# A change to a kernel

A Trainium2 kernel in raw Bass. Each change is traced through the code before it is run; then its result is given, and at the end why.

## The inputs

The reference program's inputs, by name, type and shape:

~~~text
x: float32 [8, 256, 128, 128]
L0_conv_offset_w: float32 [8, 256, 3, 3]
L0_conv_offset_b: float32 [8]
L0_conv_mod_w: float32 [4, 256, 3, 3]
L0_conv_mod_b: float32 [4]
L0_conv_kv_w: float32 [512, 256, 1, 1]
L0_conv_kv_b: float32 [512]
L0_conv_out_w: float32 [256, 256, 1, 1]
L0_conv_out_b: float32 [256]
L1_conv_weight: float32 [256, 1]
L1_conv_bias: float32 [256, 1]
~~~

## The kernel

This version passes the check below. Parts that the changes do not touch are left out, as marked.

~~~python
from contextlib import ExitStack
import concourse.bass as bass
from concourse import mybir
ALU = mybir.AluOpType
ACT = mybir.ActivationFunctionType
AX_X = mybir.AxisListType.X
F32 = mybir.dt.float32
U32 = mybir.dt.uint32
P = 128
C, H, W = 256, 128, 128
PIX = H * W
CC = C // P
G = 4
CG = C // G
NTAP = 9
NO = 3 * G
NT = NTAP * NO
NA = C + NT
ROWS = 4
BP = ROWS * W
BLOCKS = H // ROWS
PAIRS = BLOCKS // 2
NJ = ROWS * G
PATCH = 4 * CG
ENT = 2 * CG
VROWS = H
VROW = G * W * ENT
IMG = VROWS * VROW
QR = 2 * ROWS
NQ = H // QR
NH = NJ // 2
RING = 4
SAMP_FREE = 4
S0 = 4 * BP
YB = 2 * BP
NY = 8
GN1 = 8
GZ = 16
EPS_GN, EPS_Z = 1e-5, 1e-4
MAGIC = 12582912.0
def newton_factors():
    low, factors = (EPS_Z / (4 * GZ)) ** 0.5, []
    while low < 1 - 1e-9:
        f = min(2.6, 3 / (1 + low + low * low)) ** 0.5
        factors.append(f)
        low = min(f * r * (3 - (f * r) ** 2) / 2 for r in (low, 1.0))
    return factors
FACTORS = newton_factors()
def deform_zca_kernel(nc, B, x, wA, biasA, bias_off, wO, bias_o, w_z, bias_z, out):
    v2 = [nc.dram_tensor(f"v2_{j}", [IMG], F32, kind="Internal").ap() for j in range(2)]
    x1 = nc.dram_tensor("x1", [B, CC, P, PIX], F32, kind="Internal").ap()
# ... lines 52 to 57 left out
    with ctx:
        def sb(name, shape, dt=F32):
            return ctx.enter_context(nc.sbuf_tensor(name, shape, dt))
        def ps(name):
            return ctx.enter_context(nc.psum_tensor(name, [P, 512], F32))
        def sem(name):
            return ctx.enter_context(nc.semaphore(name))
# ... lines 65 to 81 left out
        taps = sb("taps", [P, 2, QR + 2, NT])
        index = sb("index", [P, H * G], U32)
        weight = sb("weight", [P, H * G * 4])
        xa_mem = sb("xa_mem", [P, 2, CC, BP])
        vring = [sb(f"vring{j}", [P, ROWS, G, 2, CG]) for j in range(2)]
        carry = [sb(f"carry{j}", [P, G, CG]) for j in range(2)]
        index_now = [sb(f"index_now{n}", [P, NJ], U32) for n in range(RING)]
        patch = [sb(f"patch{n}", [P, NJ, PATCH]) for n in range(RING)]
        samp = [sb(f"samp{j}", [P, ROWS, C]) for j in range(2)]
        sampT = sb("sampT", [P, CC, BP])
        xr = [sb(f"xr{j}", [P, CC, BP]) for j in range(2)]
        x1T = sb("x1T", [P, ROWS, CC, P + 1])
        gram = sb("gram", [P, B, CC, P + 1])
        gram_tail = sb("gram_tail", [P, B, CC, P + 1])
        xs_mem = sb("xs_mem", [P, 2, CC, BP])
        bst = sb("bst", [P, CC, BLOCKS, 6])
        mv = sb("mv", [P, CC, 2])
        msq = sb("msq", [P, CC])
        mean_x = sb("mean_x", [P, CC])
        rstd_x = sb("rstd_x", [P, CC])
        pt = {n: sb("p_" + n, [P, QR, 2 * G]) for n in ("ix", "a", "b", "c", "m0", "m1")}
        pm = {n: sb("p_" + n, [P, QR, G]) for n in ("tm", "th", "w0", "w1", "ia")}
        xa = [xa_mem[:, j, :, :] for j in range(2)]
# ... lines 105 to 108 left out
        psO = [ps(f"psO{i}") for i in range(2)]
        psG = ps("psG")
        NU = 2 + NQ
        const_ld = sem("const_ld")
# ... lines 113 to 122 left out
        xa_ld = [sem(f"xa_ld{j}") for j in range(2)]
        row_full = [[sem(f"row_full{j}{r}") for r in range(ROWS)] for j in range(2)]
        psA_free = [sem(f"psA_free{j}") for j in range(2)]
        v_row = sem("v_row")
# ... lines 127 to 130 left out
        psI_free = sem("psI_free")
# ... lines 132 to 140 left out
        sampled = [[sem(f"sampled{j}{h}") for h in range(2)] for j in range(2)]
        psT_full = [sem(f"psT_full{j}") for j in range(2)]
        psT_free = [sem(f"psT_free{j}") for j in range(2)]
# ... lines 144 to 146 left out
        x1_st = [sem(f"x1_st{j}") for j in range(2)]
        psG_full = [sem(f"psG_full{j}") for j in range(2)]
        psG_free = sem("psG_free")
        wh_v = sem("wh_v")
        wh_p = sem("wh_p")
# ... lines 152 to 163 left out
        def area(base, at, n):
            return base[:, at:at + n]
        def alone(eng):
            eng.sem_inc(passed, 1)
        def run(eng, image, first_conv):
            image(None, None, 0)
            first_conv()
            image(None, 0, 1)
            if B > 2:
                with eng.Fori(0, B - 2) as b:
                    image(b, b + 1, b + 2)
            image(B - 2, B - 1, None)
            image(B - 1, None, None)
        def pairs(eng, pair):
            pair(0, 0, 0)
            with eng.Fori(0, PAIRS // 2 - 1) as h:
                pair(eng.snap(h * 2 + 1), 1, h)
                pair(eng.snap(h * 2 + 2), 0, eng.snap(h + 1))
            pair(PAIRS - 1, 1, PAIRS // 2 - 1)
        def ends(i):
            return isinstance(i, int) and i == 0, isinstance(i, int) and i == PAIRS - 1
        def conv_of(a, s, i):
            return (s, 0) if ends(i)[1] else (a, i + 1)
        NG = PAIRS + 1
        def offsets_use(b, q, more):
            if ends(q)[1]:
                return (b + 1) * NU + (3 if more else 1)
            return b * NU + 4 + q
        xs0 = [patch[j][:, :, :].rearrange("p j e -> p (j e)").rearrange("p (c n) -> p c n", c=CC)
               for j in range(2)]
        conv_bank = {False: (*psA, *psA), True: (*psA, *psO)}
        block = ctx.enter_context(nc.Block())
        gm = area(wk, 0, CC * B).rearrange("p (c b) -> p c b", b=B)
# ... lines 197 to 211 left out
        Y = area(wk2, 256, CC * P).rearrange("p (c n) -> p c n", n=P)
        Z = area(wk2, 512, CC * P).rearrange("p (c n) -> p c n", n=P)
        T = area(wk2, 768, CC * P).rearrange("p (c n) -> p c n", n=P)
# ... lines 215 to 224 left out
        y_buf += [v[:, :, :, :, :].rearrange("p r g k e -> p (r g k e)")
                  .rearrange("p (c n) -> p c n", c=CC) for v in vring]
        y_bank = ((*psO, *psA), (*psT, psI, psG))
        mark = {}
        P_STATS = 1
        P_ROWS = P_STATS + 1
        P_GRAM = P_ROWS + CC
        P_CROSS = P_GRAM + CC * B
        P_TRACE = P_CROSS + CC
        P_PW = P_TRACE + 1
        P_CST = P_PW + CC
        @block.sync
        def _(eng):
# ... lines 238 to 245 left out
            def load_s(b, i, j):
                at = eng.snap((i * 2 + j) * BP)
                p = eng.snap((b - 1) * PAIRS + i)
                eng.wait_ge(st_used[j], p + 1)
                alone(eng)
                eng.dma_start(xs[j], x_v[bass.ds(b, 1), :, :, bass.ds(at, BP)]
                              .rearrange("a p c n -> (a p) c n")).then_inc(st_ld[j], 16)
            def load_a(b, i, j):
                at = eng.snap((i * 2 + j) * BP)
                p = eng.snap(b * PAIRS + i)
                eng.wait_ge(row_full[j][ROWS - 1], p + 1)
                alone(eng)
                eng.dma_start(xa[j], x_v[bass.ds(b, 1), :, :, bass.ds(at, BP)]
                              .rearrange("a p c n -> (a p) c n")).then_inc(xa_ld[j], 16)
            def load_r(b, i, j):
                at = eng.snap((i * 2 + j) * BP)
                p = eng.snap(b * PAIRS + i)
                eng.wait_ge(psG_full[j], p + 1)
                alone(eng)
                eng.wait_ge(x1_st[j], (b * PAIRS + i) * 16 + 16)
                alone(eng)
                eng.dma_start(xr[j][:, :, :], x_v[bass.ds(b, 1), :, :, bass.ds(at, BP)]
                              .rearrange("a p c n -> (a p) c n")).then_inc(xr_ld[j], 16)
            def image(g, a, s):
                if a is None and g is None:
                    with eng.Fori(0, PIX // S0 // 2) as i:
                        for j in range(2):
                            at = eng.snap((i * 2 + j) * S0)
                            eng.wait_ge(st0_used[j], i + 1)
                            alone(eng)
                            eng.dma_start(xs0[j], x_v[s, :, :, bass.ds(at, S0)])\
                               .then_inc(st0_ld[j], 16)
                    return
                def pair(i, m, q):
                    first, last = ends(i)
                    ca, ci = conv_of(a, s, i)
                    for j in range(2):
                        if ca is not None:
                            load_a(ca, ci, j)
                        if s is not None and first and j == 0:
                            load_s(s, 0, 0)
                            load_s(s, 0, 1)
                        if g is not None:
                            load_r(g, i, j)
                        if s is not None and not last:
                            load_s(s, i + 1, j)
                pairs(eng, pair)
            def first_conv():
                for j in range(2):
                    load_a(0, 0, j)
            run(eng, image, first_conv)
            for j in range(2):
                eng.wait_ge(psG_full[j], B * PAIRS + 1)
                eng.wait_ge(x1_st[j], B * PAIRS * 16 + 16)
                eng.wait_ge(v_st[j], B * PAIRS * 16 + 16)
            with eng.Fori(0, B) as b:
                with eng.Fori(0, PIX // YB // NY) as i:
                    for j in range(NY):
                        at = eng.snap((i * NY + j) * YB)
                        eng.wait_ge(y_st[j], (b * (PIX // YB // NY) + i) * 16 + 16)
                        alone(eng)
                        eng.dma_start(y_buf[j], x1_v[bass.ds(b, 1), :, :, bass.ds(at, YB)]
                                      .rearrange("a p c n -> (a p) c n")).then_inc(y_ld[j], 16)
            for j in range(NY):
                eng.wait_ge(y_st[j], B * (PIX // YB // NY) * 16 + 16)
        @block.vector
        def _(eng):
            eng.memset(taps[:, 0, 0, :], 0.0).then_inc(setup_v, 1)
            eng.memset(x1T[:, :, :, :], 1.0).then_inc(setup_v, 1)
            eng.memset(gram[:, :, :, :], 0.0).then_inc(setup_v, 1)
            eng.memset(carry[0][:, :, :], 0.0).then_inc(setup_v, 1)
            eng.memset(carry[1][:, :, :], 0.0).then_inc(setup_v, 1)
# ... lines 318 to 326 left out
            def take_stats(b, i, j):
                eng.wait_ge(st_ld[j], ((b - 1) * PAIRS + i) * 16 + 16)
                for c in range(CC):
                    ins = eng.bn_stats(bst[:, c, bass.ds(i * 2 + j, 1), :]
                                       .rearrange("p a s -> p (a s)"), xs[j][:, c, :])
                ins.then_inc(st_used[j], 1)
            NS = 7
            def prep(b):
                count = 0
                def step(ins):
                    nonlocal count
                    count += 1
                    ins.then_inc(st_v, 1)
                    eng.wait_ge(st_v, b * NS + count)
                first = isinstance(b, int) and b == 0
                for j in range(2):
                    if first:
                        eng.wait_ge(st0_used[j], PIX // S0 // 2 + 1)
                    else:
                        eng.wait_ge(st_used[j], b * PAIRS + 1)
                if not isinstance(b, int):
                    alone(eng)
                for c in range(CC):
                    agg = eng.bn_aggr(mv[:, c, :], bst[:, c, :, :].rearrange("p n s -> p (n s)"))
                step(agg)
                step(eng.tensor_tensor(msq[:, :], mv[:, :, 0], mv[:, :, 0], ALU.mult))
                step(eng.tensor_tensor(mv[:, :, 1], mv[:, :, 1], msq[:, :], ALU.add))
                eng.wait_ge(psI_full, b * NU + 1)
                pg = psI[:, 0:CC * 2].rearrange("p (c k) -> p c k", k=2)
                step(eng.tensor_copy(mean_x[:, :], pg[:, :, 0]))
                step(eng.tensor_tensor(msq[:, :], mean_x[:, :], mean_x[:, :], ALU.mult))
                eng.tensor_tensor(rstd_x[:, :], pg[:, :, 1], msq[:, :], ALU.subtract)\
                   .then_inc(psI_free, 1)
                eng.wait_ge(psI_free, b * NU + 2)
                step(eng.tensor_scalar(rstd_x[:, :], rstd_x[:, :], 0.0, EPS_GN, ALU.max, ALU.add))
                eng.wait_ge(st_a, b + 1)
                step(eng.reciprocal(rstd_x[:, :], rstd_x[:, :]))
                assert count == NS
                for c in range(CC):
                    eng.tensor_scalar(wB[:, c, :], wA_sb[:, c, :], rstd_x[:, c:c + 1],
                                      None, ALU.mult).then_inc(w_ready, 1)
                    eng.tensor_copy(mean_bc[:, c, :], mean_x[:, c:c + 1].to_broadcast([P, P]))\
                       .then_inc(w_ready, 1)
                eng.wait_ge(psI_full, b * NU + 2)
                eng.tensor_tensor(biasB[:, :], biasA_sb[:, :], psI[:, 0:NA], ALU.subtract)\
                   .then_inc(psI_free, 1)
                eng.wait_ge(psI_free, b * NU + 3)
            def conv_out(b, i, m, j, rows, wide):
                top = ends(i)[0]
                for r in rows:
                    k, row = r % 2, j * ROWS + r
                    eng.wait_ge(row_full[j][r], b * PAIRS + i + 2)
                    if r == 0:
                        eng.wait_ge(v_st[j], (b * PAIRS + i) * 16 + 16)
                    if r == ROWS - 1:
                        eng.wait_ge(v_dup, (b * PAIRS + i) * 10 + 5 * j + 2)
                    dst = vring[j][:, r + 1, :, 0, :] if r < ROWS - 1 else carry[j][:, :, :]
                    bank = conv_bank[wide][r]
                    eng.tensor_tensor(dst, bank[:, 0:C].rearrange("p (g e) -> p g e", g=G),
                                      biasB[:, 0:C].rearrange("p (g e) -> p g e", g=G), ALU.add)\
                       .then_inc(v_row, 1)
                    if row == 0 and top:
                        eng.memset(taps[:, 1 - m, QR + 1, :], 0.0)
                        eng.memset(taps[:, m, 0, :], 0.0)
                    elif row == 0:
                        eng.tensor_tensor(taps[:, 1 - m, QR + 1, :], bank[:, C:NA], biasB[:, C:NA],
                                          ALU.add)
                    elif row == QR - 1:
                        eng.tensor_tensor(taps[:, 1 - m, 0, :], bank[:, C:NA], biasB[:, C:NA],
                                          ALU.add)
                    eng.tensor_tensor(taps[:, m, row + 1, :], bank[:, C:NA], biasB[:, C:NA], ALU.add)\
                       .then_inc(psA_free[k], 1)
            NV = 18
            def place(b, q, more):
                ix, a, bb, cc, m0, m1 = (pt[n][:, :, :] for n in ("ix", "a", "b", "c", "m0", "m1"))
                tm, th, w0, w1, ia = (pm[n][:, :, :] for n in ("tm", "th", "w0", "w1", "ia"))
                pq = psI[:, 0:QR * NO].rearrange("p (r o) -> p r o", o=NO)
                base = (b * NQ + q) * NV
                use = offsets_use(b, q, more)
                count = 0
                def step(ins):
                    nonlocal count
                    count += 1
                    ins.then_inc(place_v, 1)
                    return base + count
                eng.wait_ge(psI_full, use)
                eng.tensor_tensor(tm, pq[:, :, 2 * G:NO],
                                  off_b[:, 2 * G:NO].unsqueeze(1).to_broadcast([P, QR, G]),
                                  ALU.add).then_inc(mod_in, 1)
                eng.tensor_tensor(a, pq[:, :, 0:2 * G], grid[:, bass.ds(q * QR, QR), :],
                                  ALU.add).then_inc(psI_free, 1)
                eng.wait_ge(psI_free, use + 1)
                position = step(eng.tensor_scalar(ix, a, W / (W - 1.0), 0.5, ALU.mult,
                                                  ALU.subtract))
                eng.wait_ge(place_v, position)
                low = step(eng.tensor_scalar(a, ix, 0.5, 0.0, ALU.subtract, ALU.max))
                eng.wait_ge(place_v, low)
                high = step(eng.tensor_scalar(a, a, W - 2.0, MAGIC, ALU.min, ALU.add))
                eng.wait_ge(place_v, high)
                corner = step(eng.tensor_scalar(a, a, MAGIC, None, ALU.subtract))
                eng.wait_ge(place_v, corner)
                distance = step(eng.tensor_tensor(ix, ix, a, ALU.subtract))
                column = step(eng.scalar_tensor_tensor(ia, a[:, :, 0:G], float(ENT),
                                                       first_patch[:, :, :], ALU.mult, ALU.add))
                eng.wait_ge(place_v, distance)
                right = step(eng.tensor_scalar(bb, ix, -1.0, 1.0, ALU.mult, ALU.add))
                right1 = step(eng.tensor_scalar(cc, ix, -1.0, 2.0, ALU.mult, ALU.add))
                eng.wait_ge(place_v, column)
                step(eng.scalar_tensor_tensor(
                    index[:, bass.ds(q * (QR * G), QR * G)].rearrange("p (r g) -> p r g", g=G),
                    a[:, :, G:2 * G], float(VROW), ia, ALU.mult, ALU.add))
                eng.wait_ge(place_v, right)
                step(eng.scalar_tensor_tensor(m0, ix, 1.0, bb, ALU.add, ALU.min))
                eng.wait_ge(place_v, right1)
                hats = step(eng.tensor_tensor(m1, ix, cc, ALU.min))
                eng.wait_ge(mod_out, b * NQ + q + 1)
                factor = step(eng.tensor_scalar(th, th, 1.0, None, ALU.add))
                eng.wait_ge(place_v, hats)
                eng.wait_ge(place_v, factor)
                step(eng.scalar_tensor_tensor(w0, m0[:, :, G:2 * G], 0.0, th, ALU.max, ALU.mult))
                rows = step(eng.scalar_tensor_tensor(w1, m1[:, :, G:2 * G], 0.0, th, ALU.max,
                                                     ALU.mult))
                eng.wait_ge(place_v, rows)
                wv = weight[:, bass.ds(q * (QR * G * 4), QR * G * 4)]\
                    .rearrange("p (r g k) -> p r g k", g=G, k=4)
                for k, (mx, wy) in enumerate(((m0, w0), (m0, w1), (m1, w0), (m1, w1))):
                    stored = step(eng.scalar_tensor_tensor(wv[:, :, :, k], mx[:, :, 0:G], 0.0, wy,
                                                           ALU.max, ALU.mult))
                eng.wait_ge(place_v, stored)
                assert count == NV
                eng.sem_inc(placed, 1)
            def sample(b, i, m, q, j, h):
                n = 2 * m + j
                half = (b * PAIRS + i) * 4 + 2 * j + h + 1
                eng.wait_ge(got[n][h], (b * (PAIRS // 2) + q) * (NH * 16) + NH * 16)
                mine = patch[n][:, h * NH:(h + 1) * NH, :]
                v4 = mine.rearrange("p t (k e) -> p (t k) e", e=CG)
                w4 = weight[:, bass.ds(((i * 2 + j) * 2 + h) * (NH * 4), NH * 4)].unsqueeze(2)\
                    .to_broadcast([P, NH * 4, CG])
                eng.tensor_tensor(v4, v4, w4, ALU.mult).then_inc(weighted, 1)
                eng.wait_ge(weighted, half)
                eng.tensor_tensor(mine[:, :, 0:ENT], mine[:, :, 0:ENT], mine[:, :, ENT:PATCH],
                                  ALU.add).then_inc(halved, 1)
                eng.wait_ge(halved, half)
                if h == 0:
                    eng.wait_ge(psT_free[CC - 1], (b * PAIRS + i) * 4 + 2 * j + SAMP_FREE - 3)
                eng.tensor_tensor(samp[j][:, 2 * h:2 * h + 2, :].rearrange("p r (g e) -> p (r g) e", g=G),
                                  mine[:, :, 0:CG], mine[:, :, CG:ENT], ALU.add)\
                   .then_inc(sampled[j][h], 1)
            def residual(b, i, j):
                eng.wait_ge(xr_ld[j], (b * PAIRS + i) * 16 + 16)
                for o in range(CC):
                    eng.wait_ge(psO_full[o], (b * PAIRS + i) * 2 + j + 2)
                    eng.scalar_tensor_tensor(xr[j][:, o, :], psO[o][:, :], bo_sb[:, o:o + 1],
                                             xr[j][:, o, :], ALU.add, ALU.add)\
                       .then_inc(psO_free[o], 1)
            def gram_add(b, i):
                eng.wait_ge(psG_full[0], b * PAIRS + i + 2)
                eng.wait_ge(psG_free, b * NG + i + 1)
                gb = gram[:, bass.ds(b, 1), :, :].rearrange("p a c n -> p (a c n)")
                eng.tensor_tensor(gb, gb, psG[:, 0:CC * (P + 1)], ALU.add).then_inc(psG_free, 1)
            def image(g, a, s):
                if a is None and g is None:
                    with eng.Fori(0, PIX // S0 // 2) as i:
                        for j in range(2):
                            eng.wait_ge(st0_ld[j], i * 16 + 16)
                            for c in range(CC):
                                for n in range(S0 // BP):
                                    at = (i * 2 + j) * (S0 // BP) + n
                                    ins = eng.bn_stats(bst[:, c, bass.ds(at, 1), :]
                                                       .rearrange("p a s -> p (a s)"),
                                                       xs0[j][:, c, n * BP:(n + 1) * BP])
                            ins.then_inc(st0_used[j], 1)
                    return
                def pair(i, m, q):
                    first, last = ends(i)
                    ca, ci = conv_of(a, s, i)
                    prepare = last and ca is not None
                    if last and a is not None and s is None:
                        eng.memset(taps[:, m, QR + 1, :], 0.0).then_inc(edge, 1)
                    for j in range(2):
                        if g is not None:
                            sample(g, i, m, q, j, 0)
                            if j == 1:
                                residual(g, i, 0)
                            elif not first:
                                residual(g, i - 1, 1)
                                gram_add(g, i - 1)
                        if s is not None and first and j == 0:
                            take_stats(s, 0, 0)
                            take_stats(s, 0, 1)
                        if prepare and j == 0:
                            if g is not None:
                                sample(g, i, m, q, j, 1)
                            prep(ca)
                            conv_out(ca, ci, 1 - m, j, range(ROWS), g is None)
                            continue
                        if ca is not None:
                            conv_out(ca, ci, 1 - m, j, (0, 1), g is None)
                        if g is not None:
                            sample(g, i, m, q, j, 1)
                        if s is not None and not last:
                            take_stats(s, i + 1, j)
                        if ca is not None:
                            conv_out(ca, ci, 1 - m, j, (2, 3), g is None)
                        if a is not None and j == 1:
                            place(a, i, s is not None)
                pairs(eng, pair)
                if g is not None:
                    residual(g, PAIRS - 1, 1)
                    gram_add(g, PAIRS - 1)
            def first_conv():
                prep(0)
                eng.sem_inc(psI_free, 1)
                for j in range(2):
                    conv_out(0, 0, 0, j, range(ROWS), True)
            run(eng, image, first_conv)
            done = 0
            def step(ins):
                nonlocal done
                done += 1
                ins.then_inc(wh_v, 1)
                eng.wait_ge(wh_v, done)
            eng.wait_ge(psG_free, B * NG + 1)
            step(eng.tensor_tensor(gram[:, :, :, :], gram[:, :, :, :], gram_tail[:, :, :, :],
                                   ALU.add))
            step(eng.tensor_copy(sums, gram[:, :, :, P:P + 1].rearrange("p b c n -> p c (b n)")))
            step(eng.tensor_scalar(st2[:, :, :, 0], sums, 1.0 / PIX, None, ALU.mult))
            for c in range(CC):
                step(eng.tensor_tensor(scr[:, c, :, :], gram[:, :, c, 0:P],
                                       ident[:, :].unsqueeze(1).to_broadcast([P, B, P]), ALU.mult))
            step(eng.tensor_reduce(var, scr, AX_X, ALU.add))
            step(eng.tensor_scalar(st2[:, :, :, 1], var, 1.0 / PIX, None, ALU.mult))
            mark["w_channels"] = done
            eng.wait_ge(wh_p, P_STATS)
# ... lines 562 to 574 left out
            for c in range(CC):
                for b in range(B):
                    step(eng.tensor_scalar(scr[:, c, b, :], gram[:, b, c, 0:P], rs[:, c, b:b + 1],
                                           None, ALU.mult))
            mark["w_scaled"] = done
# ... lines 580 to 643 left out
            with eng.Fori(0, B) as b:
                for j in range(NY):
                    eng.wait_ge(y_add[j], b * (PIX // YB // NY) + 1)
                for c in range(CC):
                    eng.tensor_scalar(amap[:, c, :], pw[:, c, :], rs[:, c, bass.ds(b, 1)], None,
                                      ALU.mult).then_inc(map_v, 1)
                    eng.tensor_copy(cnow[:, c:c + 1], cst[:, c, bass.ds(b, 1)]).then_inc(map_v, 1)
                eng.wait_ge(map_v, (b + 1) * (2 * CC))
                alone(eng)
# ... lines 653 to 662 left out
        def _(eng):
# ... lines 664 to 698 left out
            def gather(b, k, i, m, j):
                n = 2 * m + j
                eng.wait_ge(sampled[j][1], b * PAIRS + i + 1)
                eng.wait_ge(index_cp, (b * PAIRS + i) * 2 + j + 1)
                alone(eng)
# ... lines 704 to 718 left out
        def whiten_tensor(eng):
# ... lines 720 to 762 left out
            for c in range(CC):
                eng.matmul(psG[:, c * B:(c + 1) * B], pw[:, c, :], gmu[:, c, :],
                           start=True, stop=True).then_inc(wh_p, 1)
        @block.tensor
        def _(eng):
            eng.wait_ge(consts, 11)
            eng.wait_ge(const_ld, 16 * 7)
            def prep(b):
                eng.wait_ge(st_v, b * 7 + 3)
                eng.wait_ge(psI_free, b * NU + 1)
                eng.matmul(psI[:, 0:CC * 2], avg8[:, :], mv[:, :, :].rearrange("p c k -> p (c k)"),
                           start=True, stop=True).then_inc(psI_full, 1)
                eng.wait_ge(w_ready, (b + 1) * 4)
                eng.wait_ge(psI_free, b * NU + 2)
                for c in range(CC):
                    mm = eng.matmul(psI[:, 0:NA], mean_bc[:, c, :], wB[:, c, :],
                                    start=(c == 0), stop=(c == CC - 1))
                mm.then_inc(psI_full, 1)
            def conv_rows(b, i, j, rows, wide):
                if 0 in rows:
                    eng.wait_ge(xa_ld[j], (b * PAIRS + i) * 16 + 16)
                for r in rows:
                    k = r % 2
                    free = (b * PAIRS + i) * 4 + 2 * j + r // 2 + (0 if wide else 1)
                    if not (isinstance(free, int) and free == 0):
                        eng.wait_ge(psA_free[k], free)
                    for c in range(CC):
                        mm = eng.matmul(conv_bank[wide][r][:, 0:NA], xa[j][:, c, r * W:(r + 1) * W],
                                        wB[:, c, :], start=(c == 0), stop=(c == CC - 1))
                    mm.then_inc(row_full[j][r], 1)
            def offsets(b, q, m, more):
                bottom = ends(q)[1] and not more
                for k in range(2):
                    eng.wait_ge(psA_free[k], (b * PAIRS + q) * 4 + (5 if bottom else 7))
                if bottom:
                    eng.wait_ge(edge, 1)
                eng.wait_ge(psI_free, offsets_use(b, q, more))
                for t in range(NTAP):
                    dy, dx = t // 3, t % 3
                    mm = eng.matmul(psI[:, 0:QR * NO].rearrange("p (r o) -> p r o", o=NO),
                                    shift[:, dx, :],
                                    taps[:, m, dy:dy + QR, t * NO:(t + 1) * NO],
                                    start=(t == 0), stop=(t == NTAP - 1))
                mm.then_inc(psI_full, 1)
            def turn_samples(b, i, j, h):
                eng.wait_ge(sampled[j][h], b * PAIRS + i + 3)
                for c in range(CC):
                    if h == 0:
                        eng.wait_ge(psT_free[c], (b * PAIRS + i) * 4 + 2 * j + SAMP_FREE)
                    for r in (2 * h, 2 * h + 1):
                        mm = eng.transpose(psT[c][:, r * W:(r + 1) * W],
                                           samp[j][:, r, c * P:(c + 1) * P], ident[:, :])
                    if h == 1:
                        mm.then_inc(psT_full[c], 1)
            def out_conv(b, i, j):
                for h in range(CC):
                    eng.wait_ge(psT_free[h], (b * PAIRS + i) * 4 + 2 * j + SAMP_FREE + 1)
                for o in range(CC):
                    eng.wait_ge(psO_free[o], (b * PAIRS + i) * 2 + j + 1)
                    for h in range(CC):
                        mm = eng.matmul(psO[o][:, :], wO_sb[:, h, o * P:(o + 1) * P],
                                        sampT[:, h, :], start=(h == 0), stop=(h == CC - 1))
                    mm.then_inc(psO_full[o], 1)
            def turn_x1(b, i, j):
                for o in range(CC):
                    eng.wait_ge(psO_free[o], (b * PAIRS + i) * 2 + j + 2)
                for h in range(2):
                    eng.wait_ge(psT_free[h], (b * PAIRS + i) * 4 + 2 * j + SAMP_FREE + 1)
                    for r in range(2):
                        for c in range(CC):
                            at = (r * CC + c) * P
                            row = 2 * h + r
                            mm = eng.transpose(psT[h][:, at:at + P],
                                               xr[j][:, c, row * W:(row + 1) * W], ident[:, :])
                    mm.then_inc(psT_full[h], 1)
            def gram_block(b, i, j):
                first, last = ends(i)[0] and j == 0, ends(i)[1] and j == 1
                opens, closes = j == 1 or first, j == 0 or last
                for h in range(2):
                    eng.wait_ge(psT_free[h], (b * PAIRS + i) * 4 + 2 * j + SAMP_FREE + 2)
                if opens:
                    eng.wait_ge(psG_free, b * NG + (1 if first else i + 2))
                for c in range(CC):
                    for r in range(ROWS):
                        mm = eng.matmul(psG[:, c * (P + 1):(c + 1) * (P + 1)], x1T[:, r, c, 0:P],
                                        x1T[:, r, c, :], start=(opens and c == 0 and r == 0),
                                        stop=(closes and c == CC - 1 and r == ROWS - 1))
                mm.then_inc(psG_full[j], 1)
            def image(g, a, s):
                if a is None and g is None:
                    return
                def pair(i, m, q):
                    first, last = ends(i)
                    ca, ci = conv_of(a, s, i)
                    prepare = last and ca is not None
                    for j in range(2):
                        def conv(rows):
                            if ca is not None:
                                conv_rows(ca, ci, j, rows, g is None)
                        def before(part):
                            if j == 1:
                                part(g, i, 0)
                            elif not first:
                                part(g, i - 1, 1)
                        if g is None:
                            if prepare and j == 0:
                                prep(ca)
                            if j == 0:
                                conv(range(ROWS))
                            else:
                                conv((0, 1, 2))
                                offsets(a, i, m, s is not None)
                                conv((3,))
                        elif prepare and j == 0:
                            before(out_conv)
                            before(turn_x1)
                            turn_samples(g, i, j, 0)
                            before(gram_block)
                            turn_samples(g, i, j, 1)
                            prep(ca)
                            conv(range(ROWS))
                        else:
                            conv((0, 1))
                            before(out_conv)
                            before(turn_x1)
                            conv((2,))
                            if a is not None and j == 1:
                                offsets(a, i, m, s is not None)
                            turn_samples(g, i, j, 0)
                            conv((3,))
                            turn_samples(g, i, j, 1)
                            before(gram_block)
                pairs(eng, pair)
                if g is not None:
                    out_conv(g, PAIRS - 1, 1)
                    turn_x1(g, PAIRS - 1, 1)
                    gram_block(g, PAIRS - 1, 1)
            def first_conv():
                prep(0)
                eng.wait_ge(psI_free, 3)
                eng.sem_inc(psI_full, 1)
                for j in range(2):
                    conv_rows(0, 0, j, range(ROWS), True)
            run(eng, image, first_conv)
            whiten_tensor(eng)
            with eng.Fori(0, B) as b:
                eng.wait_ge(map_v, (b + 1) * (2 * CC))
                alone(eng)
                with eng.Fori(0, PIX // YB // NY) as i:
                    for j in range(NY):
                        eng.wait_ge(y_ld[j], (b * (PIX // YB // NY) + i) * 16 + 16)
                        if j < 2:
                            eng.wait_ge(y_add[j + NY - 2], b * (PIX // YB // NY) + i + 1)
                        else:
                            eng.wait_ge(y_add[j - 2], b * (PIX // YB // NY) + i + 2)
                        for k in range(CC * YB // 512):
                            c, at = k // (YB // 512), k % (YB // 512) * 512
                            mm = eng.matmul(y_bank[j % 2][k][:, :], amap[:, c, :],
                                            y_buf[j][:, c, at:at + 512], start=True, stop=True)
                        mm.then_inc(y_mm[j], 1)
        @block.scalar
        def _(eng):
            def root(b):
                eng.wait_ge(st_v, b * 7 + 6)
                eng.activation(rstd_x[:, :], rstd_x[:, :], ACT.Sqrt).then_inc(st_a, 1)
            def dup(b, i, j, rows):
                for r in rows:
                    src = vring[j][:, r + 1, :, 0, :] if r < ROWS - 1 else carry[j][:, :, :]
                    eng.wait_ge(v_row, (b * PAIRS + i) * 8 + 4 * j + r + 1)
                    if r == 0:
                        eng.activation(vring[j][:, 0, :, 0, :], carry[1 - j][:, :, :], ACT.Copy)\
                           .then_inc(v_dup, 1)
                    eng.activation(vring[j][:, r, :, 1, :], src, ACT.Copy).then_inc(v_dup, 1)
            def v_store(b, k, i, j):
                row = eng.snap((i * 2 + j) * NJ)
                eng.wait_ge(v_dup, (b * PAIRS + i) * 10 + 5 * j + 6)
                eng.dma_start(v2_rows[k][:, bass.ds(row, NJ), :],
                              vring[j][:, :, :, :, :].rearrange("p r g k e -> p (r g) (k e)"))\
                   .then_inc(v_st[j], 16)
            def samples_out(b, i, j):
                eng.wait_ge(psO_full[CC - 1], (b * PAIRS + i) * 2 + j + 1)
                for h in range(CC):
                    eng.wait_ge(psT_full[h], (b * PAIRS + i) * 4 + 2 * j + 1)
                    eng.activation(sampT[:, h, :], psT[h][:, :], ACT.Copy).then_inc(psT_free[h], 1)
            def x1_store(b, i, j):
                at = eng.snap((i * 2 + j) * BP)
                bb = eng.snap(b) if not isinstance(b, int) else b
                for o in range(CC):
                    eng.wait_ge(psO_free[o], (b * PAIRS + i) * 2 + j + 2)
                eng.dma_start(x1_v[bass.ds(bb, 1), :, :, bass.ds(at, BP)]
                              .rearrange("a p c n -> (a p) c n"), xr[j][:, :, :])\
                   .then_inc(x1_st[j], 16)
            def x1_out(b, i, j):
                eng.wait_ge(psG_full[1 - j], b * PAIRS + i + j + 1)
                for h in range(2):
                    eng.wait_ge(psT_full[h], (b * PAIRS + i) * 4 + 2 * j + 2)
                    eng.activation(x1T[:, 2 * h:2 * h + 2, :, 0:P].rearrange("p r c n -> p (r c) n"),
                                   psT[h][:, :].rearrange("p (q n) -> p q n", n=P), ACT.Copy)\
                       .then_inc(psT_free[h], 1)
            def gram_out(b):
                eng.wait_ge(psG_full[1], (b + 1) * PAIRS + 1)
                eng.activation(gram_tail[:, bass.ds(b, 1), :, :].rearrange("p a c n -> p (a c n)"),
                               psG[:, 0:CC * (P + 1)], ACT.Copy).then_inc(psG_free, 1)
            def indices(b, i, m, j):
                n = 2 * m + j
                eng.wait_ge(sampled[j][1], b * PAIRS + i + 1)
                eng.wait_ge(placed, b * NQ + i + 1)
                eng.activation(index_now[n][:, :], index[:, bass.ds((i * 2 + j) * NJ, NJ)], ACT.Copy)\
                   .then_inc(index_cp, 1)
            def modulation(b, q):
                eng.wait_ge(mod_in, b * NQ + q + 1)
                eng.activation(pm["th"][:, :, :], pm["tm"][:, :, :], ACT.Tanh).then_inc(mod_out, 1)
            def image(g, a, s, k):
                def pair(i, m, q):
                    first, last = ends(i)
                    ca, ci = conv_of(a, s, i)
                    prepare = last and ca is not None
                    for j in range(2):
                        if not last:
                            if g is not None:
                                indices(g, i + 1, 1 - m, j)
                        elif a is not None:
                            indices(a, 0, 0, j)
                        if g is not None:
                            if j == 1:
                                x1_store(g, i, 0)
                                x1_out(g, i, 0)
                            elif not first:
                                x1_store(g, i - 1, 1)
                                x1_out(g, i - 1, 1)
                        if ca is not None and not (prepare and j == 0):
                            dup(ca, ci, j, (0, 1))
                        if g is not None:
                            samples_out(g, i, j)
                        if prepare and j == 0:
                            root(ca)
                            dup(ca, ci, j, (0, 1))
                        if ca is not None:
                            dup(ca, ci, j, (2, 3))
                            if not last:
                                v_store(ca, k, ci, j)
                            elif j == 1:
                                v_store(ca, 1 - k, ci, 0)
                                v_store(ca, 1 - k, ci, 1)
                        if a is not None and j == 1:
                            modulation(a, i)
                pairs(eng, pair)
                if g is not None:
                    x1_store(g, PAIRS - 1, 1)
                    x1_out(g, PAIRS - 1, 1)
                    gram_out(g)
            root(0)
            for j in range(2):
                dup(0, 0, j, range(ROWS))
                v_store(0, 0, 0, j)
            image(None, 0, 1, 0)
            if B > 2:
                with eng.Fori(0, B // 2 - 1) as h:
                    for k in range(2):
                        image(h * 2 + k, h * 2 + k + 1, h * 2 + k + 2, 1 - k)
# ... lines 1023 to 1028 left out
            with eng.Fori(0, B) as b:
                with eng.Fori(0, PIX // YB // NY) as i:
                    for j in range(NY):
                        at = eng.snap((i * NY + j) * YB)
                        eng.wait_ge(y_add[j], b * (PIX // YB // NY) + i + 2)
                        eng.dma_start(out_v[bass.ds(b, 1), :, :, bass.ds(at, YB)]
                                      .rearrange("a p c n -> (a p) c n"), y_buf[j])\
                           .then_inc(y_st[j], 16)
def kernel(x, L0_conv_offset_w, L0_conv_offset_b, L0_conv_mod_w, L0_conv_mod_b, L0_conv_kv_w,
# ... lines 1038 to 1042 left out
    B = x.shape[0]
# ... lines 1044 to 1048 left out
    taps = np.concatenate([np.asarray(L0_conv_offset_w)[order], np.asarray(L0_conv_mod_w)])
# ... lines 1050 to 1061 left out
    args = [nc.dram_tensor(n, a.shape, mybir.dt.from_np(a.dtype), kind="ExternalInput").ap()
            for n, a in arrays.items()]
    out = nc.dram_tensor("out_dram", x.shape, F32, kind="ExternalOutput").ap()
# ... lines 1065 to 1068 left out
~~~

## The check

Each version is built for the chip and then run in the instruction-level simulator with its race detector on. The run must end, and the outputs must be finite and agree with the reference within bounds. A version can fail by a data race, a semaphore race, a deadlock, NaN or inf, wrong values, a read of memory that it has not written, or a refusal by the build. The simulator fills memory that was never written with NaN and refuses most reads of bytes that still belong to an earlier tile.

## Change 1, to the kernel above

~~~diff
--- before.py
+++ after.py
@@ -92,7 +92,6 @@
         xr = [sb(f"xr{j}", [P, CC, BP]) for j in range(2)]
         x1T = sb("x1T", [P, ROWS, CC, P + 1])
         gram = sb("gram", [P, B, CC, P + 1])
-        gram_tail = sb("gram_tail", [P, B, CC, P + 1])
         xs_mem = sb("xs_mem", [P, 2, CC, BP])
         bst = sb("bst", [P, CC, BLOCKS, 6])
         mv = sb("mv", [P, CC, 2])
@@ -184,7 +183,6 @@
             return isinstance(i, int) and i == 0, isinstance(i, int) and i == PAIRS - 1
         def conv_of(a, s, i):
             return (s, 0) if ends(i)[1] else (a, i + 1)
-        NG = PAIRS + 1
         def offsets_use(b, q, more):
             if ends(q)[1]:
                 return (b + 1) * NU + (3 if more else 1)
@@ -285,11 +283,16 @@
                         if s is not None and first and j == 0:
                             load_s(s, 0, 0)
                             load_s(s, 0, 1)
-                        if g is not None:
-                            load_r(g, i, j)
                         if s is not None and not last:
                             load_s(s, i + 1, j)
+                        if g is not None:
+                            if j == 1:
+                                load_r(g, i, 0)
+                            elif not first:
+                                load_r(g, i - 1, 1)
                 pairs(eng, pair)
+                if g is not None:
+                    load_r(g, PAIRS - 1, 1)
             def first_conv():
                 for j in range(2):
                     load_a(0, 0, j)
@@ -481,8 +484,8 @@
                                              xr[j][:, o, :], ALU.add, ALU.add)\
                        .then_inc(psO_free[o], 1)
             def gram_add(b, i):
-                eng.wait_ge(psG_full[0], b * PAIRS + i + 2)
-                eng.wait_ge(psG_free, b * NG + i + 1)
+                eng.wait_ge(psG_full[1], b * PAIRS + i + 2)
+                eng.wait_ge(psG_free, b * PAIRS + i + 1)
                 gb = gram[:, bass.ds(b, 1), :, :].rearrange("p a c n -> p (a c n)")
                 eng.tensor_tensor(gb, gb, psG[:, 0:CC * (P + 1)], ALU.add).then_inc(psG_free, 1)
             def image(g, a, s):
@@ -505,32 +508,30 @@
                     if last and a is not None and s is None:
                         eng.memset(taps[:, m, QR + 1, :], 0.0).then_inc(edge, 1)
                     for j in range(2):
+                        if ca is not None and not (prepare and j == 0):
+                            conv_out(ca, ci, 1 - m, j, (0, 1), g is None)
                         if g is not None:
                             sample(g, i, m, q, j, 0)
-                            if j == 1:
-                                residual(g, i, 0)
-                            elif not first:
-                                residual(g, i - 1, 1)
-                                gram_add(g, i - 1)
+                            sample(g, i, m, q, j, 1)
                         if s is not None and first and j == 0:
                             take_stats(s, 0, 0)
                             take_stats(s, 0, 1)
-                        if prepare and j == 0:
-                            if g is not None:
-                                sample(g, i, m, q, j, 1)
-                            prep(ca)
-                            conv_out(ca, ci, 1 - m, j, range(ROWS), g is None)
-                            continue
-                        if ca is not None:
-                            conv_out(ca, ci, 1 - m, j, (0, 1), g is None)
-                        if g is not None:
-                            sample(g, i, m, q, j, 1)
                         if s is not None and not last:
                             take_stats(s, i + 1, j)
-                        if ca is not None:
+                        if ca is not None and not (prepare and j == 0):
                             conv_out(ca, ci, 1 - m, j, (2, 3), g is None)
                         if a is not None and j == 1:
                             place(a, i, s is not None)
+                        if g is not None:
+                            if j == 1:
+                                residual(g, i, 0)
+                                if not first:
+                                    gram_add(g, i - 1)
+                            elif not first:
+                                residual(g, i - 1, 1)
+                        if prepare and j == 0:
+                            prep(ca)
+                            conv_out(ca, ci, 1 - m, j, range(ROWS), g is None)
                 pairs(eng, pair)
                 if g is not None:
                     residual(g, PAIRS - 1, 1)
@@ -547,9 +548,7 @@
                 done += 1
                 ins.then_inc(wh_v, 1)
                 eng.wait_ge(wh_v, done)
-            eng.wait_ge(psG_free, B * NG + 1)
-            step(eng.tensor_tensor(gram[:, :, :, :], gram[:, :, :, :], gram_tail[:, :, :, :],
-                                   ALU.add))
+            eng.wait_ge(psG_free, B * PAIRS + 1)
             step(eng.tensor_copy(sums, gram[:, :, :, P:P + 1].rearrange("p b c n -> p c (b n)")))
             step(eng.tensor_scalar(st2[:, :, :, 0], sums, 1.0 / PIX, None, ALU.mult))
             for c in range(CC):
@@ -804,16 +803,15 @@
                                     taps[:, m, dy:dy + QR, t * NO:(t + 1) * NO],
                                     start=(t == 0), stop=(t == NTAP - 1))
                 mm.then_inc(psI_full, 1)
-            def turn_samples(b, i, j, h):
-                eng.wait_ge(sampled[j][h], b * PAIRS + i + 3)
+            def turn_samples(b, i, j):
+                for h in range(2):
+                    eng.wait_ge(sampled[j][h], b * PAIRS + i + 3)
                 for c in range(CC):
-                    if h == 0:
-                        eng.wait_ge(psT_free[c], (b * PAIRS + i) * 4 + 2 * j + SAMP_FREE)
-                    for r in (2 * h, 2 * h + 1):
+                    eng.wait_ge(psT_free[c], (b * PAIRS + i) * 4 + 2 * j + SAMP_FREE)
+                    for r in range(ROWS):
                         mm = eng.transpose(psT[c][:, r * W:(r + 1) * W],
                                            samp[j][:, r, c * P:(c + 1) * P], ident[:, :])
-                    if h == 1:
-                        mm.then_inc(psT_full[c], 1)
+                    mm.then_inc(psT_full[c], 1)
             def out_conv(b, i, j):
                 for h in range(CC):
                     eng.wait_ge(psT_free[h], (b * PAIRS + i) * 4 + 2 * j + SAMP_FREE + 1)
@@ -836,12 +834,11 @@
                                                xr[j][:, c, row * W:(row + 1) * W], ident[:, :])
                     mm.then_inc(psT_full[h], 1)
             def gram_block(b, i, j):
-                first, last = ends(i)[0] and j == 0, ends(i)[1] and j == 1
-                opens, closes = j == 1 or first, j == 0 or last
+                opens, closes = j == 0, j == 1
                 for h in range(2):
                     eng.wait_ge(psT_free[h], (b * PAIRS + i) * 4 + 2 * j + SAMP_FREE + 2)
                 if opens:
-                    eng.wait_ge(psG_free, b * NG + (1 if first else i + 2))
+                    eng.wait_ge(psG_free, b * PAIRS + i + 1)
                 for c in range(CC):
                     for r in range(ROWS):
                         mm = eng.matmul(psG[:, c * (P + 1):(c + 1) * (P + 1)], x1T[:, r, c, 0:P],
@@ -864,6 +861,9 @@
                                 part(g, i, 0)
                             elif not first:
                                 part(g, i - 1, 1)
+                        def twice_before(part):
+                            if not first:
+                                part(g, i - 1, j)
                         if g is None:
                             if prepare and j == 0:
                                 prep(ca)
@@ -873,27 +873,28 @@
                                 conv((0, 1, 2))
                                 offsets(a, i, m, s is not None)
                                 conv((3,))
-                        elif prepare and j == 0:
-                            before(out_conv)
-                            before(turn_x1)
-                            turn_samples(g, i, j, 0)
-                            before(gram_block)
-                            turn_samples(g, i, j, 1)
-                            prep(ca)
-                            conv(range(ROWS))
                         else:
-                            conv((0, 1))
-                            before(out_conv)
-                            before(turn_x1)
-                            conv((2,))
+                            alongside = not (prepare and j == 0)
+                            if alongside:
+                                conv((0, 1))
+                            twice_before(turn_x1)
+                            if alongside:
+                                conv((2,))
                             if a is not None and j == 1:
                                 offsets(a, i, m, s is not None)
-                            turn_samples(g, i, j, 0)
-                            conv((3,))
-                            turn_samples(g, i, j, 1)
-                            before(gram_block)
+                            if alongside:
+                                conv((3,))
+                            before(turn_samples)
+                            twice_before(gram_block)
+                            before(out_conv)
+                            if not alongside:
+                                prep(ca)
+                                conv(range(ROWS))
                 pairs(eng, pair)
                 if g is not None:
+                    turn_x1(g, PAIRS - 1, 0)
+                    turn_samples(g, PAIRS - 1, 1)
+                    gram_block(g, PAIRS - 1, 0)
                     out_conv(g, PAIRS - 1, 1)
                     turn_x1(g, PAIRS - 1, 1)
                     gram_block(g, PAIRS - 1, 1)
@@ -959,10 +960,6 @@
                     eng.activation(x1T[:, 2 * h:2 * h + 2, :, 0:P].rearrange("p r c n -> p (r c) n"),
                                    psT[h][:, :].rearrange("p (q n) -> p q n", n=P), ACT.Copy)\
                        .then_inc(psT_free[h], 1)
-            def gram_out(b):
-                eng.wait_ge(psG_full[1], (b + 1) * PAIRS + 1)
-                eng.activation(gram_tail[:, bass.ds(b, 1), :, :].rearrange("p a c n -> p (a c n)"),
-                               psG[:, 0:CC * (P + 1)], ACT.Copy).then_inc(psG_free, 1)
             def indices(b, i, m, j):
                 n = 2 * m + j
                 eng.wait_ge(sampled[j][1], b * PAIRS + i + 1)
@@ -983,17 +980,17 @@
                                 indices(g, i + 1, 1 - m, j)
                         elif a is not None:
                             indices(a, 0, 0, j)
-                        if g is not None:
-                            if j == 1:
-                                x1_store(g, i, 0)
-                                x1_out(g, i, 0)
-                            elif not first:
-                                x1_store(g, i - 1, 1)
-                                x1_out(g, i - 1, 1)
+                        if g is not None and not first:
+                            x1_store(g, i - 1, j)
                         if ca is not None and not (prepare and j == 0):
                             dup(ca, ci, j, (0, 1))
                         if g is not None:
-                            samples_out(g, i, j)
+                            if not first:
+                                x1_out(g, i - 1, j)
+                            if j == 1:
+                                samples_out(g, i, 0)
+                            elif not first:
+                                samples_out(g, i - 1, 1)
                         if prepare and j == 0:
                             root(ca)
                             dup(ca, ci, j, (0, 1))
@@ -1008,9 +1005,11 @@
                             modulation(a, i)
                 pairs(eng, pair)
                 if g is not None:
+                    x1_store(g, PAIRS - 1, 0)
+                    x1_out(g, PAIRS - 1, 0)
+                    samples_out(g, PAIRS - 1, 1)
                     x1_store(g, PAIRS - 1, 1)
                     x1_out(g, PAIRS - 1, 1)
-                    gram_out(g)
             root(0)
             for j in range(2):
                 dup(0, 0, j, range(ROWS))
~~~

### Trace

1. Hunks in order.
 - `gram_tail` and `NG` go.
 - Sync: `load_r` moves after `load_s` and lags: (i-1,1) at j=0, (i,0) at j=1, (31,1) after the loop.
 - `gram_add` waits `psG_full[1]`; the stride of `psG_free` becomes PAIRS = 32.
 - Vector: conv_out(0,1) leads, both sample halves follow, conv_out(2,3) and place come next; residual, gram_add and prep come last.
 - The tail: one `step` fewer, with the wait `B * PAIRS + 1`.
 - Tensor: `turn_samples` covers both halves; `gram_block` opens at j=0 and closes at j=1; the pair order changes.
 - Scalar: `gram_out` goes; x1_store and x1_out lag by a pair; samples_out(i-1,1) runs at j=0 and (i,0) at j=1.

2. Removed names. `gram_tail` was written by `gram_out` and read by the tail add; both go. `NG` appears in three printed places, all changed. Parts of whiten_tensor, gather and kernel, and other marked lines, are left out, so a use there cannot be read. The tail's counts run through `done` and `mark`, which follow the shorter sequence. SBUF only shrinks.

3. Starting counts. Take image 0.
 - `row_full[j][r] >= i + 2` after conv i implies one starting increment; the same reasoning gives 1 for `psO_full`, `psO_free`, `psG_full` and `psG_free`.
 - `psT_free` starts at SAMP_FREE = 4, `psT_full` at 0, and `sampled` at 2.
 These are inferred from waits of the passing version; the initial increments themselves are not printed.

4. Does psT still turn in the order the counts assume? Tensor order with g:
 - pair 0, j=1: S(0,0);
 - pair 1, j=0: X(0,0), S(0,1); j=1: X(0,1), S(1,0);
 - pair 2, j=0: X(1,0), S(1,1).
 The sequence S00, X00, S01, X01, S10 gives psT_full 1, 2, 3, 4, 5. samples_out waits 4i+2j+1 and x1_out waits 4i+2j+2: the same numbers. Scalar runs SO00; XO00, SO01; XO01, SO10, in step. S(i,j) waits psT_free 4i+2j+4: S01 waits 6 = 4 + SO00 + XO00. X waits 4i+2j+5: X00 waits 5, after SO00. Counts and order agree, also for the tail X(31,0), S(31,1), X(31,1).

5. Tensor against the others at a middle pair i, j=0.
 - conv(0,1) needs vector's earlier conv_outs.
 - X(i-1,0) waits psO_free 2i, made by residual(i-1,0) at vector pair i-1, j=1.
 - conv(2), conv(3) need conv_out rows 0 and 1, now first on vector.
 - S(i-1,1) needs x1_out(i-1,0). Scalar reaches it after x1_store(i-1,0) and dup(0,1), which need only that residual and conv_out rows 0 and 1; x1_out waits psG_full[1] >= i, gram_block(i-2,1) of the pair before.
 - gram_block(i-1,0) waits psG_free >= i: gram_add(i-2) brings it to i, at the end of vector's pair i-1.
 - out_conv(i-1,1) needs samples_out(i-1,1), next on scalar, and psO_free 2i.
 Vector's sample(i,0) waits psT_free[1] >= 4i+1, samples_out(i-1,0), already passed. Its residual(i-1,1) waits out_conv(i-1,1), which does not depend on it.

6. At j=1: x1_store(i-1,1) and X(i-1,1) follow residual(i-1,1). x1_out(i-1,1) waits psG_full[0] >= i+1, given by gram_block(i-1,0). S(i,0) then waits psT_free 4i+4, exactly that x1_out. Place could deadlock if `mod_out` needed a later residual. Modulation follows samples_out(i,0), which needs S(i,0), and dup(2,3); neither needs residual(i,0). Residual(i,0) and gram_add(i-1) follow; the latter waits psG_full[1] >= i+1, gram_block(i-1,1), with no cycle.

7. The last pair with prepare. Tensor j=0: X(30,0), S(30,1), gram_block(30,0), out_conv(30,1), prep, convs. Vector: sample(31,0), residual(30,1), prep, conv_out. Scalar: samples_out(30,1) stands before `root(ca)`, so residual(30,1) can finish before vector's prep needs `st_a`. The three agree. After the loop, gram_block(31,0) waits psG_free 32, set by gram_add(30) in the j=1 half; gram_add(31) gives 33, which is the next image's b*32+1.

8. Sync. load_r(i,0) waits psG_full[0] >= i+1, gram_block(i-1,0) in tensor's pair i, j=0, and x1_store(i-1,0) on scalar in the same half; residual(i,0) comes at j=1. load_r(i-1,1) waits gram_block(i-2,1) and x1_store(i-2,1). The loads now placed before it need conv i and take_stats(i,j), earlier work. At the first pair load_s(1,0) waits take_stats(0,0), which follows sample(0,0); no load_r is needed by then.

9. xr races. gram_block(i-1,j) follows X(i-1,j) on tensor, whose matmuls complete in order per the Trainium skill's TensorE page; with the `x1_st` wait both readers of xr[j] are done before the reload. Only one x1_store per j can be outstanding, because the next residual needs that reload.

10. samp, sampT and x1T. The sample wait covers all transposes of the old samp[j], since c=1 comes after c=0. S waits `sampled` for both h. sampT is rewritten only after `psO_full[1]` of the preceding out_conv. x1_out waits on the preceding gram_block.

11. Does psG accumulate correctly? start is true only at j=0, c=0, r=0. The Trainium skill's PSUM page says first_mm clears the bits of the whole bank over the quadrants written, so c=1's first matmul overwrites; j=1 adds, and nothing else writes psG between. gram_add reads after gram_block(i,1), and the next opener waits on it. The first opener covers 258 columns, within 512. Every block pair is summed once, so no tail remains to be added. psG_free's remaining printed increments here come from vector alone.

12. Moved conv_out and sample. taps row 0 of buffer m is written by row 7, after row_full[1][3]; conv(3) still follows `offsets`, so the old row is read first. vring writes still wait v_st, carry writes v_dup. v_store of s row 0 overwrites g's v2: its preceding dup(2,3) waits v_row from conv_out(2,3), placed after both samples of (31,1), hence after all `got` waits. place(a,i) overwrites weight and index slot i after sample(g,i,1), as needed. weighted/halved keep the order 4i+2j+h+1.

13. psO at the wide-to-narrow change: out_conv(0,0) comes after narrow conv(0,1), whose psA_free wait covers the wide rows 2 and 3 read from psO. The closing sync waits still count B*PAIRS gram blocks per j.

14. Weighing: no printed line breaks an order or a count. The riskiest new access is the psG group spanning j=0 to j=1 with gram_add deferred; `eng.wait_ge(psG_free, b * PAIRS + i + 1)` together with `psG_full[1]` closes it. The residual risk lies in left-out lines that might use a removed name or a fixed count. A pass is the forecast.

Verdict before the run: it passes the check (chance of passing: 88 in 100).

### Result

The version passed the check. It also gave the right result on a Trainium2 chip.

## Why change 1 passed

A near version failed with a data race:

~~~text
RaceCondition: Single-core race (core 0)
WRITE(taps) without proper synchronization with prior op READ(taps) which is PE instruction #447, but this WRITE is only synchronized with PE instructions through #438.
Prior Instruction I-5050 :  PE Matmult wait:S[psI_free]>=R[PE_tmp_5047] out=[dt.float32@psI_set:[[512, 128], [1, 96]]] in=[dt.float32@taps_set:[[2160, 128], [108, 8], [1, 12]], dt.float32@shift_set:[[384, 128], [1, 128]]] start_tensor_calc=True stop_tensor_calc=False tile_size=(128, 128) tile_position=(0, 0) 
[cut]
~~~

From that version to this one:

~~~diff
--- before.py
+++ after.py
@@ -880,8 +880,10 @@
                             twice_before(turn_x1)
                             if alongside:
-                                conv((2, 3))
-                            before(turn_samples)
+                                conv((2,))
                             if a is not None and j == 1:
                                 offsets(a, i, m, s is not None)
+                            if alongside:
+                                conv((3,))
+                            before(turn_samples)
                             twice_before(gram_block)
                             before(out_conv)
~~~

The place easiest to break is the rewriting of `taps`. `offsets(a, i, m, ...)` reads rows `dy:dy + QR` of `taps[:, m, ...]`, row 0 included. In the same half vector runs `conv_out(ca, ci, 1 - m, j, (2, 3), ...)`, and its row QR - 1 writes `taps[:, 1 - m, 0, :]`; with 1 - m passed in, that is row 0 of buffer m. Its only guard against the pending read is `eng.wait_ge(row_full[j][r], ...)`, met by `conv((3,))`. Here `conv((3,))` is issued after `offsets`, and matmuls complete in program order (the Trainium skill's TensorE page), so the wait covers the read.

The near version ran `conv((2, 3))`, then `before(turn_samples)`, then `offsets`. Row 3's increment then said nothing about `offsets`. The counts fit: at j == 1 `turn_samples` issues 2 × 4 = 8 transposes, so #438 is the last matmul of row 3 and #447 the first tap of `offsets` (start True, stop False, a `taps` operand of 8 rows by 12). The message does not print the written address, so row 0 is the likely target.

The passing kernel was protected alike: `conv((2,))`, `offsets`, `turn_samples`, `conv((3,))`.

The trace in hindsight. The forecast was right. Step 12 decided it: "conv(3) still follows `offsets`, so the old row is read first" is the line on which the near version failed. The trace gave it one clause, and step 14 ranked psG as riskiest instead; no run shows a psG fault. Step 1 is false in one number: `BLOCKS = H // ROWS` is 32 and `PAIRS = BLOCKS // 2` is 16, not 32. The last pair is therefore 15, so the pairs 30 and 31 in steps 1, 4, 7 and 12 should read 14 and 15, and psG_free 32 and 33 in step 7 should read 16 and 17, with 16 for the 32 in its b*32+1. The orders argued there do not depend on that number. The psT_free 4i+4 of step 6 holds, and #438 to #447 fit the near version's order, the reverse of the one step 12 relied on. Step 3's starting counts rest on left-out lines, inferred from waits. Step 2 could not see the partly left-out whiten_tensor, gather and kernel. The pass settles both doubts for the simulator; the chip run separately gave the right result.

To carry over. When tensor work is reordered, check for each buffer it reads which later matmul's increment the next writer waits on, and that this matmul is still issued after the read.
